# A change to a kernel

A Trainium2 kernel in raw Bass. Each change is traced through the code before it is run; then its result is given, and at the end why.

## The inputs

From the reference program:

~~~python
kernel_name = 'mk_perceiver_d1_seqx_r2_c2c347'
~~~

The reference program's inputs, by name, type and shape:

~~~text
x: float32 [8, 128, 512]
ctx_768: float32 [8, 2048, 384]
L0_xattn_Wq: float32 [512, 512]
L0_xattn_Wk: float32 [384, 512]
L0_xattn_Wv: float32 [384, 512]
L0_xattn_Wo: float32 [512, 512]
L0_xattn_bo: float32 [512]
L0_attn_Wq: float32 [512, 512]
L0_attn_bq: float32 [512]
L0_attn_Wk: float32 [512, 512]
L0_attn_bk: float32 [512]
L0_attn_Wv: float32 [512, 512]
L0_attn_bv: float32 [512]
L0_ffn_w1: float32 [2048, 512]
L0_ffn_b1: float32 [2048]
L0_ffn_w2: float32 [512, 2048]
L0_ffn_b2: float32 [512]
~~~

## The kernel

This version passes the check below. Parts that the changes do not touch are left out, as marked.

~~~python
import concourse.bass as bass
from concourse import mybir
from contextlib import ExitStack
F32 = mybir.dt.float32
F16 = mybir.dt.float16
BF16 = mybir.dt.bfloat16
F8 = mybir.dt.float8e4
ALU = mybir.AluOpType
ACT = mybir.ActivationFunctionType
AX = mybir.AxisListType.X
P = 128
B, T, D = 8, 128, 512
S, DC = 2048, 384
HEADS, DH = 8, 64
PAIRS = HEADS // 2
QUARTERS = 4
QW = S // QUARTERS
JT = QW // P
NJ = S // P
CC = DC // P
DCH = D // P
H = 4 * D
HC = H // P
VW = 2 * DH + 2
W_SCALE = 16.0
W1_SCALE = 32.0
EXP_SCALE = DH ** -0.5 / (W_SCALE * W_SCALE)
SHIFT = 4.0
EPS = 1e-5
MASKED = -3.0e38
# ... lines 31 to 37 stand in the diff
    out = {}
    for name, shape, dt in spec:
        size = mybir.dt.size(dt)
        for n in shape[1:]:
            size *= n
        out[name] = nc.alloc_sbuf_tensor_at(name, shape, dt, offset=base)
        base += (size + 31) // 32 * 32
    return out, base
def perceiver_kernel(nc, x, ctx_t, xwq, xwk, xwv, xwo, xbo, awq, abq, awk, abk, awv, abv,
                     w1_t, b1, w2_t, b2, out):
    base0 = (nc.sbuf_base + 63) // 64 * 64
    keep, q_base = place(nc, base0, [
        ("o_all", [P, B, D], F32),
        ("ident", [P, P], F32), ("causal", [P, P], F32),
        ("bo_row", [P, D], F32), ("bv_row", [P, D], F32), ("b2_row", [P, D], F32),
        ("bq_col", [P, DCH], F32), ("bk_col", [P, DCH], F32), ("b1_col", [P, HC, 1], F32),
        ("b2_half", [P, D], F16),
# ... lines 55 to 61 stand in the diff
    odd, p_base = place(nc, ctx1_base, [
        ("ctx_h1", [P, QUARTERS, CC, QW], F16), ("ctx_l1", [P, QUARTERS, CC, QW], F16)])
    probs, raw_base = place(nc, p_base, [
        ("p_f", [P, F_RING, 2, QW], F32), ("p_h", [P, H_RING, 2, QW], F16), ("p_l", [P, L_RING, 2, QW], F16),
        ("pt_h", [P, T_RING, 2 * JT, T], F16), ("pt_l", [P, T_RING, 2 * JT, T], F16)])
    w_base = nc.sbuf_usable_end // 64 * 64 - 4 * CC * D * 2 - 4 * S * 2 - 2 * NJ * 4 * VW * 2
    staging, _ = place(nc, raw_base, [("raw", [P, 2, CC, QW], F32)])
    weights, k_base = place(nc, w_base, [
        ("wk_h", [P, CC, D], F16), ("wk_l", [P, CC, D], F16), ("wv_h", [P, CC, D], F16), ("wv_l", [P, CC, D], F16)])
    keys, v_base = place(nc, k_base, [("k_h", [P, 2, S], F16), ("k_l", [P, 2, S], F16)])
    values, end = place(nc, v_base, [("v0", [P, NJ, 4, VW], F16), ("v1", [P, NJ, 4, VW], F16)])
    assert end <= nc.sbuf_usable_end
    early_base = v_base + NJ * 4 * VW * 2
    early, early_end = place(nc, early_base, [("wv_raw", [P, CC, D], F32), ("wk_raw", [P, CC, D], F32)])
    assert early_end <= end
    first, first_end = place(nc, ctx1_base, [
        ("x_in", [P, B, D], F32), ("xt_h", [P, DCH, B * T], F16), ("xt_l", [P, DCH, B * T], F16),
        ("wq_raw", [P, DCH, D], F32), ("wq_h", [P, DCH, D], F16), ("wq_l", [P, DCH, D], F16),
    ])
    assert first_end <= raw_base
    late_w, late_w_end = place(nc, ctx0_base, [
# ... lines 83 to 90 stand in the diff
        ("v2", [P, B, D], F32),
        ("logit", [P, 2, T], F32), ("prob", [P, 2, T], F32), ("probn", [P, 2, T], F32),
        ("nmax", [P, B], F32), ("psum_row", [P, B], F32), ("prec", [P, B], F32)])
    assert attn_end <= raw_base
    resid, av_base = place(nc, raw_base, [("xr", [P, B, D], F32)])
    late_v, av_end = place(nc, av_base, [("av_h", [P, DCH, D], F16), ("av_l", [P, DCH, D], F16)])
    assert av_end <= w_base, (av_end, w_base)
    qk, qk_end = place(nc, v_base, [("q2", [P, DCH, B * T], F32), ("k2", [P, DCH, B * T], F32)])
    assert qk_end <= end
    ffn1, ffn1_end = place(nc, w_base, [("w1_h", [P, 4, DCH, P], F16), ("w1_l", [P, 4, DCH, P], F16)])
    assert ffn1_end <= k_base
    ffn_in, ffn_in_end = place(nc, k_base, [
        ("w1_raw", [P, 4, DCH, P], F32), ("w2_raw", [P, 2, D], F32), ("w2_8", [P, 2, D], F8),
        ("h_8", [P, 2, D], F8), ("y16", [P, 2, D], F16)])
    assert ffn_in_end <= v_base
    hidden, _ = place(nc, v_base, [("hq", [P, HC, B, T], BF16)])
# ... lines 107 to 113 stand in the diff
    raw = staging["raw"]
    wk_h, wk_l, wv_h, wv_l = weights.values()
    k_h, k_l = keys.values()
    v = [values["v0"], values["v1"]]
    wv_raw, wk_raw = early.values()
    x_in, xt_h, xt_l, wq_raw, wq_h, wq_l = first.values()
# ... lines 120 to 126 stand in the diff
    q2, k2 = qk.values()
    w1_h, w1_l = ffn1.values()
    w1_raw, w2_raw, w2_8, h_8, y16 = ffn_in.values()
    hq, w2_b = hidden["hq"], ffn2["w2_b"]
    head_rows = [slice(0, DH), slice(DH, P)]
    with ExitStack() as ctx:
        def psum(name, shape):
            return ctx.enter_context(nc.psum_tensor(name, shape, F32))
        def sem(name):
            return ctx.enter_context(nc.semaphore(name))
        v_ps, k_ps = psum("v_ps", [P, 512]), psum("k_ps", [P, 512])
        e_ps = [psum("e_ps0", [P, 2, 512]), psum("e_ps1", [P, 2, 512])]
        o_ps = [psum("o_ps0", [P, 512]), psum("o_ps1", [P, 512])]
        kv_bank = [v_ps, k_ps]
        t_bank = [e_ps[0][:, 0, :], e_ps[0][:, 1, :], e_ps[1][:, 0, :], e_ps[1][:, 1, :]]
# ... lines 142 to 171 left out
        v_split = sem("v_split")
        k_filled = sem("k_filled")
        k_hi = sem("k_hi")
        k_split = sem("k_split")
# ... lines 176 to 181 left out
        p_full = sem("p_full")
        p_split = sem("p_split")
        pt_h_landed = [sem(f"pt_h_landed{i}") for i in range(T_RING)]
        pt_l_landed = [sem(f"pt_l_landed{i}") for i in range(T_RING)]
        pv_done = sem("pv_done")
# ... lines 187 to 192 stand in the diff
        wx_split = sem("wx_split")
        xr_landed = [sem(f"xr_landed{r}") for r in range(B)]
        tr_filled = sem("tr_filled")
        tr_hi = sem("tr_hi")
        tr_split = sem("tr_split")
        xb_ready = sem("xb_ready")
        acc_filled = sem("acc_filled")
        x1_ready = sem("x1_ready")
        ln_step = sem("ln_step")
        xn2_ready = sem("xn2_ready")
# ... lines 203 to 230 left out
        E_LAG, X_LAG, PV_LAG = 1, 2, 5
        def stage_of(s):
            return s // QUARTERS, s % QUARTERS
        def pair_of(n):
            return n // PAIRS, n % PAIRS
        def v_tiles_of(s):
            n, q = stage_of(s)
            b, p = pair_of(n)
            return b, p // 2, 8 * (p % 2) + 2 * q
# ... lines 240 to 253 stand in the diff
                sp.dma_start(x_in[:, r, :], x[r]).then_inc(x_landed[r], 16)
            sp.dma_start(wq_raw[:, :, :], xwq.rearrange("(c p) n -> p c n", p=P)).then_inc(wq_landed, 16)
            sp.dma_start(wv_raw[:, :, :], xwv.rearrange("(c p) n -> p c n", p=P)).then_inc(wv_landed, 16)
            def load_ctx(i):
                if i >= 2:
                    sp.wait_ge(ctx_split, i - 1)
                b, q = i // QUARTERS, i % QUARTERS
                sp.dma_start(raw[:, i % 2, :, :], ctx_t[b, q].rearrange("c p n -> p c n")).then_inc(raw_landed[i % 2], 16)
            load_ctx(0)
            sp.dma_start(wk_raw[:, :, :], xwk.rearrange("(c p) n -> p c n", p=P)).then_inc(wk_landed, 16)
            load_ctx(1)
            for row, src in ((bo_row, xbo), (bv_row, abv), (b2_row, b2)):
                sp.dma_start(row[:, :], src.rearrange("(a n) -> a n", a=1).broadcast_to([P, D]))\
                    .then_inc(small_landed, 16)
            for col, src in ((bq_col[:, :], abq), (bk_col[:, :], abk), (b1_col[:, :, 0], b1)):
# ... lines 269 to 274 stand in the diff
                if s >= T_RING:
                    sp.wait_ge(pv_done, s - T_RING + 1)
                sp.dma_start_transpose(pt_h[:, at, :, :], p_h[:, s % H_RING, :, :].rearrange("p h j -> p (h j)"))\
                    .then_inc(pt_h_landed[at], 16)
# ... lines 279 to 284 stand in the diff
                sp.dma_start(w1_raw[:, i % 4, :, :], w1_t[i]).then_inc(w1_raw_landed[i % 4], 16)
            def load_w2(i):
                if i >= 2:
                    sp.wait_ge(w2_q8, i - 1)
                sp.dma_start(w2_raw[:, i % 2, :], w2_t[i * P:(i + 1) * P, :]).then_inc(w2_raw_landed[i % 2], 16)
            sp.wait_ge(e_filled, SLOTS)
            for i in range(8):
                load_w1(i)
            sp.wait_ge(mm2_filled, 24)
# ... lines 294 to 298 left out
            for r in range(B):
                sp.wait_ge(y_ready, r + 1)
                sp.dma_start(out[r], xr[:, r, :]).then_inc(out_stored, 16)
            sp.wait_ge(out_stored, 16 * B)
        @block.tensor
        def _(pe):
            def three_passes(acc, lefts, rights, n):
                (lh, ll), (rh, rl) = lefts, rights
                todo = [(lh, rh, c) for c in range(n)] + [(ll, rh, c) for c in range(n)] + [(lh, rl, c) for c in range(n)]
                for i, (a, m, c) in enumerate(todo):
                    mm = pe.matmul(acc, a(c), m(c), start=(i == 0), stop=(i == len(todo) - 1))
                return mm
            def value_tiles(s):
                b, g, j0 = v_tiles_of(s)
                pe.wait_ge(ctx_split, QUARTERS * b + j0 // JT + 1)
                if s:
                    pe.wait_ge(v_split, s)
                ch, cl = ctx_h[b % 2], ctx_l[b % 2]
                cols = slice(4 * g * DH, 4 * g * DH + 4 * DH)
                for j in (j0, j0 + 1):
                    rows = slice(j % JT * P, j % JT * P + P)
                    half = (j - j0) * 256
                    mm = three_passes(v_ps[:, half:half + 256],
                                      (lambda c: ch[:, j // JT, c, rows], lambda c: cl[:, j // JT, c, rows]),
                                      (lambda c: wv_h[:, c, cols], lambda c: wv_l[:, c, cols]), CC)
                mm.then_inc(v_filled, 1)
            def key_quarter(s):
                n, q = stage_of(s)
                b, p = pair_of(n)
                pe.wait_ge(ctx_split, QUARTERS * b + q + 1)
                if s:
                    pe.wait_ge(k_split, s)
                ch, cl = ctx_h[b % 2], ctx_l[b % 2]
                cols = slice(p * P, p * P + P)
                three_passes(k_ps[:, :], (lambda c: wk_h[:, c, cols], lambda c: wk_l[:, c, cols]),
                             (lambda c: ch[:, q, c, :], lambda c: cl[:, q, c, :]), CC).then_inc(k_filled, 1)
            def scores(s):
                n, q = stage_of(s)
                b, p = pair_of(n)
                pe.wait_ge(k_split, s + 1)
                if s >= 2:
                    pe.wait_ge(p_full, 2 * s - 2)
                tokens, cols = slice(b * T, b * T + T), slice(q * QW, q * QW + QW)
                for left, right, first, last in ((q_h, k_h, True, False), (q_h, k_l, False, False), (q_l, k_h, False, True)):
                    for h, rows in enumerate(head_rows):
                        mm = pe.matmul(e_ps[s % 2][:, h, :], left[rows, p, tokens], right[rows, n % 2, cols],
                                       start=first, stop=last)
                mm.then_inc(e_filled, 1)
            def weighted_values(s):
# ... lines 348 to 353 left out
                pe.wait_ge(v_split, QUARTERS * (PAIRS * b + 2 * g + q // 2) + (4 * q + 3) % 8 // 2 + 1)
# ... lines 355 to 357 left out
                for h in range(2):
                    for j in range(JT):
# ... lines 360 to 363 left out
                        mm = pe.matmul(acc_bank[:, h * VW:h * VW + DH + 1], pt_l[:, s % T_RING, h * JT + j, :],
                                       v[g][:, tile, 2 * (p % 2) + h, 0:DH + 1],
                                       start=False, stop=(j == JT - 1), skip_group_check=True)
                mm.then_inc(pv_done, 1)
            def turn_x(r):
# ... lines 369 to 371 left out
                for c in range(DCH):
                    mm = pe.transpose(t_bank[r % 4][:, c * P:c * P + P], x_in[:, r, c * P:c * P + P], ident[:, :])
                mm.then_inc(xt_filled, 1)
            def first_q_tile():
                pe.wait_ge(xt_hi, 4)
                pe.wait_ge(wq_hi, DCH)
                for c in range(DCH):
                    pe.matmul(v_ps[:, :], wq_h[:, c, 0:P], xt_h[:, c, 0:512], start=(c == 0), stop=False)
                pe.wait_ge(wq_split, DCH)
                for c in range(DCH):
                    pe.matmul(v_ps[:, :], wq_l[:, c, 0:P], xt_h[:, c, 0:512], start=False, stop=False)
                pe.wait_ge(xt_split, 4)
                for c in range(DCH):
                    mm = pe.matmul(v_ps[:, :], wq_h[:, c, 0:P], xt_l[:, c, 0:512], start=False, stop=(c == DCH - 1))
                mm.then_inc(q_filled, 1)
            def q_tile(i):
                half, p = i // 4, i % 4
# ... lines 389 to 392 left out
                three_passes(kv_bank[i % 2][:, :],
                             (lambda c: wq_h[:, c, p * P:p * P + P], lambda c: wq_l[:, c, p * P:p * P + P]),
                             (lambda c: xt_h[:, c, half * 512:half * 512 + 512],
                              lambda c: xt_l[:, c, half * 512:half * 512 + 512]), DCH).then_inc(q_filled, 1)
# ... lines 397 to 409 left out
            def steady(s):
                if s < SLOTS:
                    value_tiles(s)
                    if s == 0:
                        pe.wait_ge(wk_split, 1)
                    key_quarter(s)
                if 0 <= s - PV_LAG < SLOTS:
                    weighted_values(s - PV_LAG)
                if 0 <= s - E_LAG < SLOTS:
                    scores(s - E_LAG)
            for s in range(SLOTS):
# ... lines 421 to 436 stand in the diff
                    pe.wait_ge(logit_masked, B)
                else:
                    pe.wait_ge(tr_split, at - 1)
                for c in range(DCH):
# ... lines 441 to 453 stand in the diff
                             (lambda c: w_h[0][:, c, :], lambda c: w_l[0][:, c, :]), DCH).then_inc(acc_filled, 1)
            def project(i):
                half, what, t = i // 12, i % 12 // 4, i % 4
# ... lines 457 to 463 stand in the diff
                        pe.wait_ge(mm2_copied_a, copied_a)
                    else:
                        pe.wait_ge(mm2_copied_v, copied_v)
                acc = t_bank[i % 4]
                if what < 2:
                    cols, rows = slice(t * P, t * P + P), slice(half * 512, half * 512 + 512)
                    mm = three_passes(acc, (lambda c: w_h[1 + what][:, c, cols], lambda c: w_l[1 + what][:, c, cols]),
                                      (lambda c: at_h[:, c, rows], lambda c: at_l[:, c, rows]), DCH)
                else:
                    rows = slice((4 * half + t) * P, (4 * half + t) * P + P)
                    mm = three_passes(acc, (lambda c: at_h[:, c, rows], lambda c: at_l[:, c, rows]),
                                      (lambda c: w_h[3][:, c, :], lambda c: w_l[3][:, c, :]), DCH)
                mm.then_inc(mm2_filled, 1)
            def logits(b):
# ... lines 478 to 480 left out
                else:
                    pe.wait_ge(tr_split, turn_at(1, B - 1) + 1)
                rows = slice(b * P, b * P + P)
                for c in range(DCH):
                    mm = pe.matmul(kv_bank[0][:, 0:T], k2[:, c, rows], q2[:, c, rows], start=(c == 0), stop=(c == DCH - 1))
# ... lines 486 to 492 left out
            def hidden_product(block, j):
                half = j // 4
                pe.wait_ge(w1_split, 4 * block + j % 4 + 1)
                if block == 0:
                    pe.wait_ge(tr_split, turn_at(2, 4 * half + 3) + 1)
# ... lines 498 to 500 left out
                    pe.wait_ge(h_q8, 8 * block + j - 3)
                rows = slice(half * 512, half * 512 + 512)
                three_passes(t_bank[j % 4], (lambda c: w1_h[:, j % 4, c, :], lambda c: w1_l[:, j % 4, c, :]),
                             (lambda c: at_h[:, c, rows], lambda c: at_l[:, c, rows]), DCH).then_inc(h_filled, 1)
            def output_row(r, slot):
# ... lines 506 to 521 stand in the diff
            for i in range(4):
                turn(1, 4 + i)
                project(i)
            for i in range(4, 13):
                project(i)
            logits(0)
# ... lines 528 to 533 left out
            for i in range(17, 20):
                project(i)
                turn(2, i - 17)
            project(20)
            logits(4)
            turn(2, 3)
# ... lines 540 to 546 left out
            turn(2, 4)
            turn(2, 5)
            hidden_product(0, 2)
            turn(2, 6)
            turn(2, 7)
# ... lines 552 to 566 left out
        def _(act):
# ... lines 568 to 578 left out
            def turned_high_x(r):
                act.wait_ge(xt_filled, r + 1)
                act.activation(xt_h[:, :, r * P:r * P + P], t_bank[r % 4].rearrange("p (c n) -> p c n", c=DCH),
                               ACT.Copy).then_inc(xt_hi, 1)
            def q_high(i):
                half, p = i // 4, i % 4
                act.wait_ge(q_filled, i + 1)
                act.activation(q_h[:, p, half * 512:half * 512 + 512], kv_bank[i % 2][:, :], ACT.Copy).then_inc(q_hi, 1)
# ... lines 587 to 595 left out
            def v_high(s):
# ... lines 597 to 602 left out
                act.activation(v[g][:, j0:j0 + 2, :, 0:DH], v_ps[:, :].rearrange("p (j h d) -> p j h d", j=2, d=DH),
                               ACT.Copy).then_inc(v_hi, 1)
            def k_high(s):
# ... lines 606 to 609 left out
                act.activation(k_h[:, n % 2, q * QW:q * QW + QW], k_ps[:, :], ACT.Copy).then_inc(k_hi, 1)
            def quarter_bias(s):
                n, q = stage_of(s)
                act.wait_ge(e_maxed, s + 1)
                act.activation(bias[:, n % 2, :, q], q_max[:, s % 2, :], ACT.Identity, scale=EXP_SCALE, bias=SHIFT)\
                    .then_inc(bias_ready, 1)
            def fade_of(n):
# ... lines 617 to 619 left out
                for h in range(2):
                    ins = act.activation(fade[:, n % 2, h, :], bias[:, n % 2, h, :], ACT.Exp, scale=-1.0, bias=low[:, n % 2, h, :])
                ins.then_inc(fade_ready, 1)
            def exps(s, h):
# ... lines 624 to 629 left out
                act.activation(p_h[:, s % H_RING, h, :], e_ps[s % 2][:, h, :], ACT.Exp, scale=EXP_SCALE,
                               bias=bias[:, n % 2, h, q:q + 1]).then_inc(p_hi, 1)
                act.activation(p_f[:, s % F_RING, h, :], e_ps[s % 2][:, h, :], ACT.Exp, scale=EXP_SCALE,
                               bias=bias[:, n % 2, h, q:q + 1]).then_inc(p_full, 1)
# ... lines 634 to 653 left out
            def load_ctx(i):
                act.wait_ge(ctx_split, i - 1)
                b, q = i // QUARTERS, i % QUARTERS
                act.dma_start(raw[:, i % 2, :, :], ctx_t[b, q].rearrange("c p n -> p c n")).then_inc(raw_landed[i % 2], 16)
            def load_weight(i):
                k = weight_slot(i)
                if i < 2 * CC:
                    act.wait_ge(ctx_split, B * QUARTERS - 1 + k // CC)
                else:
# ... lines 663 to 668 stand in the diff
                    quarter_bias(x)
                if s < SLOTS:
                    v_high(s)
                if 0 <= x < SLOTS:
                    exps(x, 0)
                if s < SLOTS:
                    k_high(s)
                if 0 <= x < SLOTS:
                    exps(x, 1)
                    if x % QUARTERS == 3:
                        fade_of(x // QUARTERS)
            for s in range(SLOTS):
                n, q = stage_of(s)
                steady(s)
                if s < 2:
                    ctx_high(s + 2)
                if q == 1 and QUARTERS + n < B * QUARTERS:
                    ctx_high(QUARTERS + n)
                if q == 3 and EARLY_CTX + n < B * QUARTERS:
                    load_ctx(EARLY_CTX + n)
                if s == SLOTS - 17:
                    for i in range(2 * CC):
# ... lines 691 to 700 stand in the diff
                act.wait_ge(mm2_filled, i + 1)
                dst, col = ((q2, bq_col), (k2, bk_col))[what]
                act.activation(dst[:, t, half * 512:half * 512 + 512], t_bank[i % 4], ACT.Identity,
                               bias=col[:, t:t + 1], scale=1.0 / W_SCALE).then_inc(mm2_copied_a, 1)
            def prob_exp(b):
# ... lines 706 to 708 left out
                act.activation(prob[:, b % 2, :], logit[:, b % 2, :], ACT.Exp, bias=nmax[:, b:b + 1],
                               accum_out=psum_row[:, b:b + 1]).then_inc(prob_ready, 1)
            def hidden_round(block, j):
                m = 8 * block + j
                act.wait_ge(h_filled, m + 1)
                if m >= 2:
# ... lines 715 to 729 stand in the diff
                if i < 3:
                    turned_high(1, 5 + i)
            for i in range(4, 8):
                q_or_k(i)
            for i in range(12, 16):
# ... lines 735 to 737 left out
            for i in range(17, 20):
                q_or_k(i)
                turned_high(2, i - 17)
            prob_exp(4)
            turned_high(2, 3)
            for b in range(5, B):
                prob_exp(b)
            for j in range(8):
                hidden_round(0, j)
                for r in {1: (4, 5), 2: (6, 7)}.get(j, ()):
                    turned_high(2, r)
# ... lines 749 to 752 left out
        def _(dve):
            def row_stats(rows):
                for r in rows:
                    dve.wait_ge(x_landed[r], 16)
                    dve.bn_stats(stats[:, r, :], x_in[:, r, :]).then_inc(norm_step, 1)
                dve.wait_ge(norm_step, 2 * rows[0] + len(rows))
                for r in rows:
                    dve.bn_aggr(mean_var[:, r, :], stats[:, r, :]).then_inc(norm_step, 1)
            def row_norm(rows):
                dve.wait_ge(rstd_ready, x_groups.index(rows) + 1)
                for r in rows:
                    dve.tensor_scalar(x_in[:, r, :], x_in[:, r, :], mean_var[:, r, 0:1], rstd[:, r:r + 1],
                                      ALU.subtract, ALU.mult).then_inc(xn_ready, 1)
            def wq_low(c):
                dve.wait_ge(wq_hi, c + 1)
                dve.scalar_tensor_tensor(wq_l[:, c, :], wq_raw[:, c, :], W_SCALE, wq_h[:, c, :],
                                         ALU.mult, ALU.subtract).then_inc(wq_split, 1)
            def wv_low():
                dve.wait_ge(wv_hi, 1)
                dve.scalar_tensor_tensor(wv_l[:, :, :], wv_raw[:, :, :], W_SCALE, wv_h[:, :, :],
                                         ALU.mult, ALU.subtract).then_inc(wv_split, 1)
            def wk_low():
                dve.wait_ge(wk_hi, 1)
                dve.scalar_tensor_tensor(wk_l[:, :, :], wk_raw[:, :, :], W_SCALE, wk_h[:, :, :],
                                         ALU.mult, ALU.subtract).then_inc(wk_split, 1)
            def turned_low_x(r):
                dve.wait_ge(xt_hi, r + 1)
                rows = slice(r * P, r * P + P)
                dve.tensor_tensor(xt_l[:, :, rows], t_bank[r % 4].rearrange("p (c n) -> p c n", c=DCH),
                                  xt_h[:, :, rows], ALU.subtract).then_inc(xt_split, 1)
            def q_low(i):
                half, p = i // 4, i % 4
                cols = slice(half * 512, half * 512 + 512)
                dve.wait_ge(q_hi, i + 1)
                dve.tensor_tensor(q_l[:, p, cols], kv_bank[i % 2][:, :], q_h[:, p, cols], ALU.subtract).then_inc(q_split, 1)
            def v_low(s):
                b, g, j0 = v_tiles_of(s)
                dve.wait_ge(v_hi, s + 1)
                dve.tensor_tensor(v[g][:, j0:j0 + 2, :, DH + 1:2 * DH + 1],
                                  v_ps[:, :].rearrange("p (j h d) -> p j h d", j=2, d=DH),
                                  v[g][:, j0:j0 + 2, :, 0:DH], ALU.subtract).then_inc(v_split, 1)
            def k_low(s):
# ... lines 795 to 797 left out
                dve.tensor_tensor(k_l[:, n % 2, cols], k_ps[:, :], k_h[:, n % 2, cols], ALU.subtract).then_inc(k_split, 1)
            def quarter_maximum(s):
                dve.wait_ge(e_filled, s + 1)
                dve.tensor_reduce(q_max[:, s % 2, :], e_ps[s % 2][:, :, :], AX, ALU.max, negate=True).then_inc(e_maxed, 1)
            def stage_low(n):
                dve.wait_ge(bias_ready, 4 * n + 4)
                dve.tensor_reduce(low[:, n % 2, :, :], bias[:, n % 2, :, :], AX, ALU.min).then_inc(low_ready, 1)
            def accumulate(s):
                n, q = stage_of(s)
                dve.wait_ge(pv_done, s + 1)
                if q == 0:
                    dve.wait_ge(fade_ready, n + 1)
                    if n >= 2:
                        dve.wait_ge(o_ready, n - 1)
                else:
                    dve.wait_ge(acc_ready, s)
                for h in range(2):
                    new, total, faded = o_ps[s % 2][:, h * VW:h * VW + VW], acc[:, n % 2, h, :], fade[:, n % 2, h, q:q + 1]
                    if q == 0:
                        ins = dve.tensor_scalar(total, new, faded, None, ALU.mult)
                    else:
                        ins = dve.scalar_tensor_tensor(total, new, faded, total, ALU.mult, ALU.add)
                ins.then_inc(acc_ready, 1)
            def o_reciprocal(n):
                dve.wait_ge(acc_ready, 4 * n + 4)
                if n:
                    dve.wait_ge(o_ready, n)
                dve.reciprocal(o_rec[:, :, :], acc[:, n % 2, :, DH:DH + 1]).then_inc(o_rec_ready, 1)
            def split_weight(i):
                k = weight_slot(i)
                hi, lo = w_h[i // 4][:, i % 4, :], w_l[i // 4][:, i % 4, :]
                src = raw[:, k // CC, k % CC, :]
                dve.wait_ge(wx_landed[k], 16 * (i // (2 * CC)) + 16)
                dve.tensor_scalar(hi, src, W_SCALE, None, ALU.mult).then_inc(wx_hi, 1)
                dve.wait_ge(wx_hi, i + 1)
                dve.scalar_tensor_tensor(lo, src, W_SCALE, hi, ALU.mult, ALU.subtract).then_inc(wx_split, 1)
# ... lines 834 to 856 left out
            def steady(s):
                done = s - PV_LAG - 1
                if 0 <= s - X_LAG < SLOTS:
                    quarter_maximum(s - X_LAG)
                if 0 <= done < SLOTS:
                    accumulate(done)
                    if done % QUARTERS == 3:
                        o_reciprocal(done // QUARTERS)
                if s < SLOTS:
                    v_low(s)
                if 0 <= s - X_LAG < SLOTS and (s - X_LAG) % QUARTERS == 3:
                    stage_low((s - X_LAG) // QUARTERS)
                if s < SLOTS:
                    k_low(s)
            for s in range(SLOTS):
                steady(s)
                if s >= SLOTS - 16:
                    split_weight(s - SLOTS + 16)
            def turned_low(what, r):
# ... lines 876 to 884 stand in the diff
                dve.wait_ge(ln_step, i + 1)
                dve.bn_aggr(mean_var[:, r, :], stats[:, r, :]).then_inc(var_ready, 1)
            def norm(i):
                r = i % B
                dve.wait_ge(rstd_ready, len(x_groups) + i + 1)
                dve.tensor_scalar(o_all[:, r, :], xr[:, r, :], mean_var[:, r, 0:1], rstd[:, r:r + 1],
                                  ALU.subtract, ALU.mult).then_inc(xn2_ready, 1)
            def residual(r):
                dve.wait_ge(acc_filled, r + 1)
                dve.wait_ge(xb_ready, r + 1)
                dve.scalar_tensor_tensor(xr[:, r, :], out_bank(r), 1.0 / (W_SCALE * W_SCALE), xr[:, r, :],
                                         ALU.mult, ALU.add).then_inc(x1_ready, 1)
                dve.wait_ge(x1_ready, r + 1)
                row_moments(r)
            def v_rows(i):
                half, t = i // 12, i % 4
                dve.wait_ge(mm2_filled, i + 1)
                dve.scalar_tensor_tensor(v2[:, 4 * half + t, :], t_bank[i % 4], 1.0 / W_SCALE, bv_row[:, :],
                                         ALU.mult, ALU.add).then_inc(mm2_copied_v, 1)
            def mask_logits(b):
# ... lines 905 to 907 left out
                dve.tensor_tensor(logit[:, b % 2, :], kv_bank[0][:, 0:T], causal[:, :], ALU.add).then_inc(logit_masked, 1)
                dve.wait_ge(logit_masked, b + 1)
                dve.tensor_reduce(nmax[:, b:b + 1], logit[:, b % 2, :], AX, ALU.max, negate=True).then_inc(nmax_ready, 1)
            def prob_norm(b):
# ... lines 912 to 916 left out
                dve.tensor_scalar(probn[:, b % 2, :], prob[:, b % 2, :], prec[:, b:b + 1], D ** -0.5,
                                  ALU.mult, ALU.mult).then_inc(probn_ready, 1)
            def add_read(b):
                dve.wait_ge(read_filled, b + 1)
                dve.wait_ge(x1n_ready, b + 1)
                dve.tensor_tensor(xr[:, b, :], r_bank[b % 2][:, :], xr[:, b, :], ALU.add).then_inc(x2_ready, 1)
                dve.wait_ge(x2_ready, b + 1)
                row_moments(B + b)
            def w1_high(block, j):
# ... lines 926 to 928 left out
                dve.tensor_scalar(w1_h[:, j, :, :], w1_raw[:, j, :, :], W1_SCALE, None, ALU.mult).then_inc(w1_hi, 1)
                dve.wait_ge(w1_hi, 4 * block + j + 1)
                dve.scalar_tensor_tensor(w1_l[:, j, :, :], w1_raw[:, j, :, :], W1_SCALE, w1_h[:, j, :, :],
                                         ALU.mult, ALU.subtract).then_inc(w1_split, 1)
# ... lines 933 to 938 left out
            def hidden_block(block, more):
                for j in range(8):
                    half, m = j // 4, 8 * block + j
                    dve.wait_ge(h_q8, m + 1)
                    dve.tensor_copy(hq[:, 4 * block + j % 4, 4 * half:4 * half + 4, :],
                                    h_8[:, j % 2, :].rearrange("p (r n) -> p r n", r=4)).then_inc(h_ready, 1)
                    if block == 0:
                        for r in {1: (4, 5), 2: (6, 7)}.get(j, ()):
                            turned_low(2, r)
                    if half and more:
# ... lines 949 to 967 stand in the diff
            turned_low(1, 4)
            residual(7)
            norm(7)
            for r in range(5, B):
                turned_low(1, r)
# ... lines 973 to 979 left out
            for b in range(4):
                mask_logits(b)
                prob_norm(b)
                if b >= 1:
                    add_read(b - 1)
                    norm(B + b - 1)
            add_read(3)
            norm(B + 3)
            for r in range(3):
                turned_low(2, r)
# ... lines 990 to 992 left out
            turned_low(2, 3)
            for b in range(5, B):
# ... lines 995 to 998 left out
                norm(B + b - 1)
            add_read(7)
            norm(B + 7)
# ... lines 1002 to 1004 left out
            for r in range(B):
# ... lines 1006 to 1008 left out
                dve.tensor_tensor(xr[:, r, :], xr[:, r, :], y16[:, r % 2, :], ALU.add).then_inc(y_ready, 1)
        @block.gpsimd
        def _(pool):
# ... lines 1012 to 1019 left out
            pool.memset(v[0][:, :, :, DH:DH + 1], 1.0).then_inc(v_ones, 1)
# ... lines 1021 to 1025 left out
            def x_inverse_deviation(rows):
                rows_at = slice(rows[0], rows[-1] + 1)
                pool.wait_ge(norm_step, 2 * rows[-1] + 2)
                inverse_root(mean_var[:, rows_at, 1], rstd[:, rows_at], exponent[:, rows_at], x_groups.index(rows))
            def ctx_low(i):
                b, q = i // QUARTERS, i % QUARTERS
                pool.wait_ge(ctx_hi, i + 1)
                pool.tensor_tensor(ctx_l[b % 2][:, q, :, :], raw[:, i % 2, :, :], ctx_h[b % 2][:, q, :, :],
                                   ALU.subtract).then_inc(ctx_split, 1)
            def p_low(s):
                pool.wait_ge(p_full, 2 * s + 2)
                pool.wait_ge(p_hi, 2 * s + 2)
                if s >= L_RING:
                    pool.wait_ge(pt_l_landed[(s - L_RING) % T_RING], 16 * ((s - L_RING) // T_RING) + 16)
                pool.tensor_tensor(p_l[:, s % L_RING, :, :], p_f[:, s % F_RING, :, :], p_h[:, s % H_RING, :, :],
                                   ALU.subtract).then_inc(p_split, 1)
            def o_norm(n):
                b, p = pair_of(n)
                pool.wait_ge(o_rec_ready, n + 1)
# ... lines 1045 to 1052 stand in the diff
            ctx_low(1)
            pool.wait_ge(wv_split, 1)
            pool.wait_ge(wk_split, 1)
            pool.memset(v[1][:, :, :, DH:DH + 1], 1.0).then_inc(v_ones, 1)
            pool.memset(v[1][:, :, :, VW - 1:VW], 0.0).then_inc(v_ones, 1)
            for s in range(SLOTS):
                n, q = stage_of(s)
                if s >= X_LAG:
                    p_low(s - X_LAG)
                done = s - PV_LAG - 1
                if done >= 0 and done % QUARTERS == 3:
                    o_norm(done // QUARTERS)
                if s < 2:
                    ctx_low(s + 2)
                if q == 1 and QUARTERS + n < B * QUARTERS:
                    ctx_low(QUARTERS + n)
            def add_bias(r):
                pool.wait_ge(xr_landed[r], 16)
                pool.tensor_tensor(xr[:, r, :], xr[:, r, :], bo_row[:, :], ALU.add).then_inc(xb_ready, 1)
            def inverse_deviation(i):
                r = i % B
                pool.wait_ge(var_ready, i + 1)
                inverse_root(mean_var[:, r, 1:2], rstd[:, r:r + 1], exponent[:, 0:1], len(x_groups) + i)
            def add_norm(r):
# ... lines 1077 to 1095 stand in the diff
            for i in range(B, 2 * B):
                inverse_deviation(i)
def kernel(**inputs):
    import numpy as np
    import concourse.bacc as bacc
    from concourse.bass_utils import run_bass_kernel_spmd
    a = {k: np.asarray(t) for k, t in inputs.items()}
    columns = lambda t: np.ascontiguousarray(t.reshape(-1, P).T)
    arrays = {
        "x": a["x"],
        "ctx_t": np.ascontiguousarray(a["ctx_768"].reshape(B, QUARTERS, QW, CC, P).transpose(0, 1, 3, 4, 2)),
# ... lines 1107 to 1110 left out
        "w1_t": np.ascontiguousarray(a["L0_ffn_w1"].reshape(HC, P, DCH, P).transpose(0, 3, 2, 1)),
        "b1": columns(a["L0_ffn_b1"]),
        "w2_t": np.ascontiguousarray(a["L0_ffn_w2"].T), "b2": a["L0_ffn_b2"],
# ... lines 1114 to 1119 left out
    args.append(nc.dram_tensor("out_0", (B, T, D), F32, kind="ExternalOutput").ap())
# ... lines 1121 to 1123 left out
~~~

## The check

Each version is built for the chip and then run in the instruction-level simulator with its race detector on. The run must end, and the outputs must be finite and agree with the reference within bounds. A version can fail by a data race, a semaphore race, a deadlock, NaN or inf, wrong values, a read of memory that it has not written, or a refusal by the build. The simulator fills memory that was never written with NaN and refuses most reads of bytes that still belong to an earlier tile.

## Change 1, to the kernel above

~~~diff
--- before.py
+++ after.py
@@ -31,7 +31,6 @@
 SLOTS = B * PAIRS * QUARTERS
 STAGES = B * PAIRS
 F_RING, H_RING, L_RING, T_RING = 2, 3, 2, 3
-DRAIN = 7
 EARLY_CTX = 6
 BLOCKS = HC // 4
 def place(nc, base, spec):
@@ -55,7 +54,9 @@
         ("stats", [P, B, 6], F32), ("mean_var", [P, B, 2], F32), ("rstd", [P, B], F32), ("exponent", [P, B], F32),
         ("q_max", [P, 2, 2], F32), ("bias", [P, 2, 2, QUARTERS], F32), ("low", [P, 2, 2, 1], F32),
         ("fade", [P, 2, 2, QUARTERS], F32), ("acc", [P, 2, 2, VW], F32), ("o_rec", [P, 2, 1], F32), ("o_sum", [P, 2, DH], F32),
+        ("o_f", [P, 2, DH], F32),
     ])
+    waiting, _ = place(nc, base0, [("o_half", [P, B, 2, D], F16)])
     queries, ctx0_base = place(nc, q_base, [("q_h", [P, PAIRS, B * T], F16), ("q_l", [P, PAIRS, B * T], F16)])
     even, ctx1_base = place(nc, ctx0_base, [
         ("ctx_h0", [P, QUARTERS, CC, QW], F16), ("ctx_l0", [P, QUARTERS, CC, QW], F16)])
@@ -83,8 +84,7 @@
         ("wo_h", [P, DCH, D], F16), ("wo_l", [P, DCH, D], F16), ("aq_h", [P, DCH, D], F16), ("aq_l", [P, DCH, D], F16),
         ("ak_h", [P, DCH, D], F16), ("ak_l", [P, DCH, D], F16)])
     assert late_w_end <= ctx1_base
-    out_turned, ot_end = place(nc, ctx1_base, [("ot_h", [P, DCH, B * T], F16), ("ot_l", [P, DCH, B * T], F16)])
-    assert ot_end <= p_base
+    assert PAIRS == DCH
     turned, at_end = place(nc, q_base, [("at_h", [P, DCH, B * T], F16), ("at_l", [P, DCH, B * T], F16)])
     assert at_end <= ctx0_base
     attn, attn_end = place(nc, p_base, [
@@ -107,7 +107,7 @@
     ffn2, ffn2_end = place(nc, ctx0_base, [("w2_b", [P, HC, D], BF16)])
     assert ffn2_end <= ctx1_base
     (o_all, ident, causal, bo_row, bv_row, b2_row, bq_col, bk_col, b1_col, b2_half, stats, mean_var, rstd, exponent,
-     q_max, bias, low, fade, acc, o_rec, o_sum) = keep.values()
+     q_max, bias, low, fade, acc, o_rec, o_sum, o_f) = keep.values()
     q_h, q_l = queries.values()
     ctx_h, ctx_l = [even["ctx_h0"], odd["ctx_h1"]], [even["ctx_l0"], odd["ctx_l1"]]
     p_f, p_h, p_l, pt_h, pt_l = probs.values()
@@ -120,7 +120,8 @@
     w_h = [late_w["wo_h"], late_w["aq_h"], late_w["ak_h"], late_v["av_h"]]
     w_l = [late_w["wo_l"], late_w["aq_l"], late_w["ak_l"], late_v["av_l"]]
     w_dram = [xwo, awq, awk, awv]
-    ot_h, ot_l = out_turned.values()
+    ot_h, ot_l = q_h, q_l
+    o_half = waiting["o_half"]
     at_h, at_l = turned.values()
     v2, logit, prob, probn, nmax, psum_row, prec = attn.values()
     xr = resid["xr"]
@@ -187,6 +188,9 @@
         acc_ready = sem("acc_ready")
         o_rec_ready = sem("o_rec_ready")
         o_sum_ready = sem("o_sum_ready")
+        o_f_ready = sem("o_f_ready")
+        o_hi = sem("o_hi")
+        ot_landed = [sem(f"ot_landed{b}") for b in range(B)]
         o_ready = sem("o_ready")
         wx_landed = [sem(f"wx_landed{i}") for i in range(2 * CC)]
         wx_hi = sem("wx_hi")
@@ -240,14 +244,13 @@
         def weight_slot(i):
             return i % (2 * CC)
         x_groups = [range(0, 2), range(2, 4), range(4, B)]
-        turns = [(0, r) for r in range(B - 1)] + [(1, 0), (1, 1), (0, B - 1)] + [(1, r) for r in range(2, B)] + \
-            [(2, r) for r in range(B)]
+        turns = [(1, r) for r in range(B)] + [(2, r) for r in range(B)]
         def turn_at(what, r):
             return turns.index((what, r))
         def turn_bank(what, r):
             return kv_bank[1 if what == 2 and r < 4 else turn_at(what, r) % 2]
         def out_bank(r):
-            return t_bank[r % 2 if r < 4 else r - 4]
+            return [v_ps, k_ps, t_bank[0], t_bank[1], v_ps, k_ps, t_bank[2], t_bank[3]][r][:, :]
         @block.sync
         def _(sp):
             for r in range(4):
@@ -269,6 +272,10 @@
                 sp.dma_start(col, src).then_inc(small_landed, 16)
             for i in range(2, EARLY_CTX):
                 load_ctx(i)
+            def turn_output(b):
+                sp.wait_ge(o_ready, PAIRS * b + PAIRS)
+                for i, half in enumerate((ot_h, ot_l)):
+                    sp.dma_start_transpose(half[:, :, b * T:b * T + T], o_half[:, b, i, :]).then_inc(ot_landed[b], 16)
             for s in range(SLOTS):
                 at = s % T_RING
                 sp.wait_ge(p_hi, 2 * s + 2)
@@ -279,6 +286,9 @@
                 sp.wait_ge(p_split, s + 1)
                 sp.dma_start_transpose(pt_l[:, at, :, :], p_l[:, s % L_RING, :, :].rearrange("p h j -> p (h j)"))\
                     .then_inc(pt_l_landed[at], 16)
+                if s >= 19 and s % 16 == 3:
+                    turn_output((s - 19) // 16)
+            turn_output(B - 1)
             def load_w1(i):
                 if i >= 4:
                     sp.wait_ge(w1_split, i - 3)
@@ -421,16 +431,9 @@
                 steady(s)
             def turn(what, r):
                 at = turn_at(what, r)
-                if what == 0:
-                    pe.wait_ge(o_ready, PAIRS * r + PAIRS)
-                elif what == 1:
-                    pe.wait_ge(xn2_ready, r + 1)
-                else:
-                    pe.wait_ge(xn2_ready, B + r + 1)
-                if at == 0:
-                    pe.wait_ge(v_split, SLOTS)
-                elif at == 1:
-                    pe.wait_ge(k_split, SLOTS)
+                pe.wait_ge(xn2_ready, at + 1)
+                if at < 2:
+                    pe.wait_ge(x1_ready, 5 + at)
                 elif what == 2 and r < 4:
                     pe.wait_ge(tr_split, at)
                 elif what == 2 and r == 4:
@@ -441,13 +444,17 @@
                     mm = pe.transpose(turn_bank(what, r)[:, c * P:c * P + P], o_all[:, r, c * P:c * P + P], ident[:, :])
                 mm.then_inc(tr_filled, 1)
             def project_out(r):
-                pe.wait_ge(tr_split, turn_at(0, r) + 1)
+                pe.wait_ge(ot_landed[r], 32)
                 if r == 0:
                     pe.wait_ge(wx_split, 4)
+                    pe.wait_ge(v_split, SLOTS)
+                elif r == 1:
+                    pe.wait_ge(k_split, SLOTS)
+                elif r in (2, 3):
                     pe.wait_ge(p_full, 2 * SLOTS - 2)
-                elif r in (2, 3, 4, 5):
-                    pe.wait_ge(x1_ready, r - 1)
-                elif r == 6:
+                elif r in (4, 5):
+                    pe.wait_ge(x1_ready, r - 3)
+                else:
                     pe.wait_ge(p_full, 2 * SLOTS)
                 rows = slice(r * P, r * P + P)
                 three_passes(out_bank(r), (lambda c: ot_h[:, c, rows], lambda c: ot_l[:, c, rows]),
@@ -457,7 +464,7 @@
                 pe.wait_ge(wx_split, 4 * what + 8)
                 pe.wait_ge(tr_split, turn_at(1, 4 * half + 3) + 1)
                 if i < 4:
-                    pe.wait_ge(x1_ready, 5 + i)
+                    pe.wait_ge(x1_ready, (3, 4, 7, 8)[i])
                 else:
                     copied_a, copied_v = 8 * ((i - 4) // 12) + min((i - 4) % 12 + 1, 8), 4 * ((i - 4) // 12) + (i - 4) % 12 - 7
                     if (i - 4) % 12 < 8:
@@ -506,16 +513,12 @@
                 for i in range(HC):
                     mm = pe.matmul(r_bank[slot][:, :], hq[:, i, r, :], w2_b[:, i, :], start=(i == 0), stop=(i == HC - 1))
                 mm.then_inc(y_filled, 1)
-            for s in range(SLOTS, SLOTS + DRAIN):
+            for s in range(SLOTS, SLOTS + PV_LAG):
                 steady(s)
-                for r in {0: (0, 1), 1: (2,), 2: (3,), 3: (4,), 4: (5,), 5: (6,)}.get(s - SLOTS, ()):
-                    turn(0, r)
-                if s > SLOTS:
-                    project_out(s - SLOTS - 1)
+                for r in ((0, 1), (2,), (3,), (4,), (5, 6))[s - SLOTS]:
+                    project_out(r)
             turn(1, 0)
             turn(1, 1)
-            project_out(6)
-            turn(0, B - 1)
             turn(1, 2)
             turn(1, 3)
             project_out(7)
@@ -663,6 +666,10 @@
                     act.wait_ge(wx_split, i - 2 * CC + 1)
                 act.dma_start(raw[:, k // CC, k % CC, :], w_dram[i // 4][(i % 4) * P:(i % 4 + 1) * P, :])\
                     .then_inc(wx_landed[k], 16)
+            def load_x(r, after):
+                if after:
+                    act.wait_ge(wx_split, after)
+                act.dma_start(xr[:, r, :], x[r]).then_inc(xr_landed[r], 16)
             def steady(s):
                 x = s - X_LAG
                 if 0 <= x < SLOTS:
@@ -691,10 +698,14 @@
                         load_weight(i)
                 if 2 * CC <= s - SLOTS + 20 < 16:
                     load_weight(s - SLOTS + 20)
+                if s == SLOTS - 4:
+                    for r in (6, 7):
+                        load_x(r, 0)
+                if s >= SLOTS - 3:
+                    load_x(s - SLOTS + 3, s - SLOTS + 16)
             def turned_high(what, r):
                 act.wait_ge(tr_filled, turn_at(what, r) + 1)
-                dst = ot_h if what == 0 else at_h
-                act.activation(dst[:, :, r * P:r * P + P], turn_bank(what, r)[:, :].rearrange("p (c n) -> p c n", c=DCH),
+                act.activation(at_h[:, :, r * P:r * P + P], turn_bank(what, r)[:, :].rearrange("p (c n) -> p c n", c=DCH),
                                ACT.Copy).then_inc(tr_hi, 1)
             def q_or_k(i):
                 half, what, t = i // 12, i % 12 // 4, i % 4
@@ -715,15 +726,12 @@
                     act.wait_ge(h_ready, m - 1)
                 act.activation(h_8[:, j % 2, :], t_bank[j % 4], ACT.Relu, bias=b1_col[:, 4 * block + j % 4, :],
                                scale=1.0 / W1_SCALE, saturate=False).then_inc(h_q8, 1)
-            act.wait_ge(wx_split, 16)
-            for r in range(B):
-                act.dma_start(xr[:, r, :], x[r]).then_inc(xr_landed[r], 16)
-            for s in range(SLOTS, SLOTS + 6):
+            for r in (3, 4, 5):
+                load_x(r, 16)
+            for s in range(SLOTS, SLOTS + X_LAG):
                 steady(s)
-                for r in {0: (0, 1), 1: (2,), 2: (3,), 3: (4,), 4: (5,), 5: (6,)}.get(s - SLOTS, ()):
-                    turned_high(0, r)
-            for turned_at in range(B - 1, B + 5):
-                turned_high(*turns[turned_at])
+            for r in range(5):
+                turned_high(1, r)
             act.wait_ge(small_landed, 96)
             for i in range(4):
                 q_or_k(i)
@@ -876,9 +884,8 @@
                 at = turn_at(what, r)
                 dve.wait_ge(tr_hi, at + 1)
                 rows = slice(r * P, r * P + P)
-                hi, lo = (ot_h, ot_l) if what == 0 else (at_h, at_l)
-                dve.tensor_tensor(lo[:, :, rows], turn_bank(what, r)[:, :].rearrange("p (c n) -> p c n", c=DCH),
-                                  hi[:, :, rows], ALU.subtract).then_inc(tr_split, 1)
+                dve.tensor_tensor(at_l[:, :, rows], turn_bank(what, r)[:, :].rearrange("p (c n) -> p c n", c=DCH),
+                                  at_h[:, :, rows], ALU.subtract).then_inc(tr_split, 1)
             def row_moments(i):
                 r = i % B
                 dve.bn_stats(stats[:, r, :], xr[:, r, :]).then_inc(ln_step, 1)
@@ -949,19 +956,18 @@
                         w1_high(block + 1, j % 4)
                     if j % 2 == 0:
                         w2_round(block, j // 2)
-            for s in range(SLOTS, SLOTS + DRAIN):
+            steady(SLOTS)
+            for s in range(SLOTS + 1, SLOTS + PV_LAG + 1):
                 steady(s)
-                for r in {0: (0, 1), 1: (2,), 2: (3,), 3: (4,), 4: (5,), 5: (6,)}.get(s - SLOTS, ()):
-                    turned_low(0, r)
-                if s > SLOTS:
-                    residual(s - SLOTS - 1)
+                residual(s - SLOTS - 1)
                 if s > SLOTS + 1:
                     norm(s - SLOTS - 2)
+            residual(5)
+            norm(4)
             turned_low(1, 0)
             turned_low(1, 1)
             residual(6)
             norm(5)
-            turned_low(0, 7)
             turned_low(1, 2)
             norm(6)
             turned_low(1, 3)
@@ -1045,8 +1051,13 @@
                 pool.tensor_tensor(o_sum[:, :, :], acc[:, n % 2, :, 0:DH], acc[:, n % 2, :, DH + 1:2 * DH + 1], ALU.add)\
                     .then_inc(o_sum_ready, 1)
                 pool.wait_ge(o_sum_ready, n + 1)
-                pool.tensor_tensor(o_all[:, b, p * P:p * P + P].rearrange("p (h d) -> p h d", h=2), o_sum[:, :, :],
-                                   o_rec[:, :, :].broadcast_to([P, 2, DH]), ALU.mult).then_inc(o_ready, 1)
+                pool.tensor_tensor(o_f[:, :, :], o_sum[:, :, :], o_rec[:, :, :].broadcast_to([P, 2, DH]), ALU.mult)\
+                    .then_inc(o_f_ready, 1)
+                pool.wait_ge(o_f_ready, n + 1)
+                hi, lo = [o_half[:, b, i, p * P:p * P + P].rearrange("p (h d) -> p h d", h=2) for i in range(2)]
+                pool.tensor_copy(hi, o_f[:, :, :]).then_inc(o_hi, 1)
+                pool.wait_ge(o_hi, n + 1)
+                pool.tensor_tensor(lo, o_f[:, :, :], hi, ALU.subtract).then_inc(o_ready, 1)
             for rows in x_groups:
                 x_inverse_deviation(rows)
             ctx_low(0)
@@ -1077,19 +1088,21 @@
                 pool.wait_ge(xn2_ready, r + 1)
                 pool.tensor_tensor(xr[:, r, :], xr[:, r, :], o_all[:, r, :], ALU.add).then_inc(x1n_ready, 1)
             pool.wait_ge(small_landed, 96)
-            for s in range(SLOTS, SLOTS + 6):
-                if s - X_LAG < SLOTS:
-                    p_low(s - X_LAG)
-                done = s - PV_LAG - 1
-                if done % QUARTERS == 3:
-                    o_norm(done // QUARTERS)
-                add_bias(s - SLOTS)
-                if s > SLOTS + 1:
-                    inverse_deviation(s - SLOTS - 2)
-            add_bias(6)
-            inverse_deviation(4)
-            add_bias(7)
-            for r in (5, 6, 7):
+            add_bias(0)
+            p_low(SLOTS - 2)
+            add_bias(1)
+            p_low(SLOTS - 1)
+            o_norm(STAGES - 2)
+            add_bias(2)
+            inverse_deviation(0)
+            for r in range(3, 6):
+                add_bias(r)
+                inverse_deviation(r - 2)
+            o_norm(STAGES - 1)
+            for r in (6, 7):
+                add_bias(r)
+                inverse_deviation(r - 2)
+            for r in (6, 7):
                 inverse_deviation(r)
             for r in range(B):
                 add_norm(r)
~~~

### Trace

**Step 1, hunks in order.**
- DRAIN goes.
- `o_f` (512 B) is added. `o_half` aliases `o_all` at `base0`.
- `out_turned` goes, and `ot_h, ot_l = q_h, q_l`.
- New semaphores are `o_f_ready`, `o_hi` and `ot_landed[8]`.
- `turns` loses kind 0, and `out_bank` is remapped.
- SP gains `turn_output`.
- PE changes: waits in `turn`, `project_out` and `project`, and the tail loop.
- ACT changes: `load_x` inside the main loop, and a shorter tail.
- DVE changes: `turned_low` and the tail.
- Pool changes: `o_norm` writes fp16 halves, and the tail is unrolled.

**Step 2, space.** Does 512 B fit?
- `keep`: 16384+1024+6144+128+1024+320+192+2080+32+512+512 = 28352.
- Queries give 44736, the two ctx sets 93888, and probs put `raw_base` at 124608.
- `xr` and `av` end at 149184 + base0.
- `w_base` is the usable end minus 12288+16384+33280 = 61952. With the Trainium skill's SBUF size table (224 KiB less 16 KiB scratch, 212992) that is 151040, a margin of 1856 less base0.
- base0 is not printed. The assertion holds for any small base0.
- `first` ends at 118464, below `raw_base`.

**Step 3, `o_half` over `o_all`.** Row b is 2·512·2 = 2048 B in both views. Can `norm(r)` overwrite row r while the transposes read it? `norm(r)` follows `residual(r)`, which waits `acc_filled >= r+1`, and `project_out(r)` waited `ot_landed[r] >= 32`, both transposes at full count. The 32 is the sum of all increments that semaphore ever gets, so no partial count can meet it. Meanwhile `o_norm(31)` writes only row 7, while the earlier norms write rows 0 to 6.

**Step 4, `ot` over `q`, then `at` over `ot`.** `turn_output(b)` writes columns b·128..+127 of `q_h`/`q_l`. Among the scores, only those of batch b read them. The chain is e_filled, e_maxed, exps, transposes, `pv_done`, `acc_ready`, `o_rec_ready`, `o_ready >= 4b+4`, so those reads are over. `at_h` lies at `q_base` too. `turned_high(1, r)` writes columns r after `turn(1, r)`, which waits `xn2_ready >= r+1`, hence after `residual(r)` and `project_out(r)`. Columns match columns, so the in-place reuse is ordered.

**Step 5, transpose form.** The source is `o_half[:, b, i, :]`, [128, 512] fp16. The destination is [128, 4, 128] fp16 with starts at multiples of 256 B above `q_base`, itself 32-byte aligned. This meets the DMA page's dtype, partition and alignment rules. Block c holds feature c·128+p on partition p, as `project_out` expects against `w_h[0][:, c, :]`. The skill's warning about two transposing streams does not bite: every transpose printed is issued on SP, one stream.

**Step 6, `o_norm`.** `o_f` is written, `o_f_ready >= n+1` waited, `hi` copied, `o_hi >= n+1` waited, `lo` subtracted. All operands are SBUF, legal for Pool. Can the next `o_norm` overwrite `o_f` or `o_sum` early? It waits `o_rec_ready >= n+2`; that reciprocal waits `o_ready >= n+1`, carried by the `lo` subtraction itself.

**Step 7, SP blocking.** At s = 19, SP waits `o_ready >= 4`. `o_norm(3)` has done = 15 at Pool s = 21, right after `p_low(19)`, whose output SP has already waited for. It needs `pv_done` 16, PE s = 20, using transposes up to slot 15. Scores 19 need `p_full >= 36`, exps 17. Nothing there needs SP slot 20. The last in-loop one is s = 115, b = 6, `o_ready >= 28`: `o_norm(27)`, done = 111, Pool s = 117, the same distance. b = 7 comes after the loop.

**Step 8, x loads.** `xr` row k equals raw slot k for k < 6; rows 6 and 7 lie past the 12288 B of `raw` and nothing printed uses them earlier. Slots 0, 1, 2, 3 last hold weights 12, 13, 14, 15. Trips: s = 125 `load_x(0, 13)`, 126 `(1, 14)`, 127 `(2, 15)`, then rows 3 to 5 at 16. Each threshold covers the last reader. Could ACT deadlock? At s = 125 it needs `split_weight(12)` from DVE s = 124; at 127, split 14 from DVE s = 126, whose `quarter_maximum(124)` needs only scores 124 and exps 122. DVE s = 125 wants bias 123, which ACT issues at the start of s = 125.

**Step 9, banks.** Rows 0 and 1 use v_ps and k_ps after `v_split`/`k_split >= 128`. Rows 2 and 3 use e_ps0, last used by slot 126: `p_full >= 254` is exactly exps 126, which follow its maximum. Rows 4 and 5 reuse v_ps and k_ps after `x1_ready` 1 and 2. Rows 6 and 7 use e_ps1 after 256. `turn(1,0)` needs row 4 evacuated, wait 5; `turn(1,1)` needs 6. `project(0..3)` on t0..t3 need rows 2, 3, 6, 7: (3, 4, 7, 8). Later `tr_split` waits of kind 1 use `at - 1`: at = 2 waits 1, freeing v_ps. Kind 2 starts at 8 instead of 16, same parity, and `xn2_ready >= at + 1` equals B+r+1.

**Step 10, tail by hand.**
- PE: 128 does weighted 123, scores 127, rows 0 and 1; 129 row 2; 130 row 3; 131 row 4; 132 weighted 127, rows 5 and 6.
- DVE: 128 accumulate 122; 129 accumulate 123, `o_reciprocal(30)`, `residual(0)`; 130 accumulate 124, `residual(1)`, `norm(0)`; 133 accumulate 127, `o_reciprocal(31)`, `residual(4)`, `norm(3)`.
- ACT: 128 and 129 finish exps 127 and `fade_of(31)`, which accumulate 124 needs.
- Pool: bias 0, p_low 126, bias 1, p_low 127, `o_norm(30)`, bias 2, deviation 0, then 1 to 3, `o_norm(31)`.

Deviation 3 needs `residual(3)` at DVE 132, and `o_norm(31)` needs DVE 133, whose `norm(3)` has deviation 3 already. `norm(4)` follows bias 6 and deviation 4. Row 4 at PE 131 needs only `residual(0)`. No cycle appears. Lines 348 to 353 of `weighted_values` are left out; a wait there on accumulation two slots back would also be met.

**Step 11, after the tail.** ACT turns rows 0 to 4, then alternates with `q_or_k`; PE does turns 0 to 3, row 7, then turn 4 and `project(0)`. Row 7 waits `ot_landed[7]`, from SP after `o_norm(31)`. DVE does `turned_low` 0 and 1, `residual(6)`, then 2, 3, 4 and `residual(7)`; `project(3)` waits `x1_ready >= 8`, and turn 4 precedes it. The orders agree. The removed `wx_split >= 16` wait lives on in `load_x(3, 16)`.

**Step 12, weighing.** No fault was found. The riskiest access is the DMA write into live `q_h`, closed by `sp.wait_ge(o_ready, PAIRS * b + PAIRS)`. What remains doubtful is the unseen base0 against a margin near 1.8 KiB, and the strided transpose destination. The forecast is a pass.

Verdict before the run: it passes the check (chance of passing: 84 in 100).

### Result

The version passed the check. It also gave the right result on a Trainium2 chip.

## Why change 1 passed

A near version deadlocked:

~~~text
DeadlockException: Deadlock detected!
simulate(): machine quiescent with 31 timeline(s) still parked — deadlock:
  core 0 I-12402: parked on SemWait { wait: SyncWait { sync_type: semaphore, id: 186, ant_name: Some("tr_filled"), wait_mode: sem_ge_imm, wait_value: Some(1), wait_reg: None }, receive_overhead_ns: 8 }
  core 0 I-14232: parked on SemWait { wait: SyncWait { sync_type: semaphore, id: 169, ant_name: Some("o_ready"), wait_mode: sem_ge_imm, wait_value: Some(31), wait_reg: None }, receive_overhead_ns: 7 }
[cut]
~~~

From that version to this one:

~~~diff
--- before.py
+++ after.py
@@ -1093,4 +1093,5 @@
             add_bias(1)
             p_low(SLOTS - 1)
+            o_norm(STAGES - 2)
             add_bias(2)
             inverse_deviation(0)
~~~

The easiest place to break was Pool's unrolled tail. The SLOTS loop reaches `done` = 121 at s = 127, so its last `o_norm` is n = 29, and `o_ready` stands at 30. `o_norm(STAGES - 2)` supplies number 31 and `o_norm(STAGES - 1)` number 32.

On DVE, `o_reciprocal(31)` first runs `dve.wait_ge(o_ready, n)`, that is 31, and only then raises `o_rec_ready` to 32, which Pool's `o_norm(31)` waits for.

The near version lacks the `o_norm(STAGES - 2)` call. Its message shows `o_ready` with `wait_value: Some(31)`; among the printed waits only `o_reciprocal(31)` has that value. Pool is then likely parked on `o_rec_ready` 32, in the cut part. DVE sticks before `residual(4)`, so `x1_ready` stops at 4, `turn(1, 0)` waits for 5, and ACT's `turned_high(1, 0)` shows as `tr_filled` 1.

The call's place is sound too: `o_reciprocal(30)` comes at DVE s = 129, ahead of `residual(0)`, and waits for `acc_ready` 124, raised just before it, and for `o_ready` 30, so Pool's `o_norm(30)` waits for nothing that Pool issues after it. The rule comes from the code: each stage must raise `o_ready` once, before the next stage's reciprocal.

The trace in hindsight. The forecast was right. Step 10 decided it, listing `o_norm(30)` between `p_low` 127 and bias 2 and pairing it with `o_reciprocal(30)` at DVE 129; step 6 had stated the counter-wait "that reciprocal waits o_ready >= n+1". Step 10 did not join the two into the count 30, 31, 32, the near version's fault. Step 2 rested partly on the value of `base0`, which is not printed, and step 10 (lines 348 to 353 of `weighted_values`) partly on unseen lines. The pass settles the build's space assertions and the strided transpose destination; the correct chip result supports that transpose on hardware. Step 12 named the write into `q_h` as riskiest; the near run tests another line.

To carry over. When a loop's drain is unrolled by hand, count each per-stage semaphore from the loop's last increment to its final wait, and check that every stage's call is present and placed before the work that waits on it.
